# A change to a kernel

A Trainium2 kernel in raw Bass. Each change is traced through the code before it is run; then its result is given, and at the end why.

## The inputs

From the reference program:

~~~python
kernel_name = 'mk_gnn_resnorm_d1_gnn_r8_f4eb6c'
_drawn_inputs = setup_inputs
def setup_inputs(seed: int=0):
    np.random.seed(seed)
    _w = jnp.asarray
    def _rec_inputs():
        import jax
        import jax.numpy as jnp
        _gk = jax.random.key(seed)
        x = -0.0005121 + 1.001 * jax.random.normal(jax.random.fold_in(_gk, 1), (12500, 64), jnp.float32)
        src = jax.random.randint(jax.random.fold_in(_gk, 2), (200000,), 0, 12500, jnp.int32)
        dst = jnp.minimum((12500 * jax.random.uniform(jax.random.fold_in(_gk, 3), (200000,)) ** 2.0).astype(jnp.int32), 99999)
        _o = jnp.argsort(dst, stable=True)
        src = src[_o]
        dst = dst[_o]
        edge_attr_32 = 0.000216709 + 1.00012 * jax.random.normal(jax.random.fold_in(_gk, 12), (200000, 32), jnp.float32)
        return (x, src, dst, edge_attr_32)
    x, src, dst, edge_attr_32 = _rec_inputs()
    def _L0_gnn_setup():
        import jax, jax.numpy as jnp
        import numpy as np
        N_NODES = 6250
        N_EDGES = 100000
        D_NODE = 64
        D_EDGE = 32
        D_HID = 128
        def _mlp(x, W1, b1, W2, b2):
            return jax.nn.relu(x @ W1 + b1) @ W2 + b2
        key = jax.random.key(seed)
        ks = jax.random.split(key, 12)
        inp = {'nodes': jax.random.normal(ks[0], (N_NODES, D_NODE), dtype=jnp.float32), 'row': jax.random.randint(ks[1], (N_EDGES,), 0, N_NODES, dtype=jnp.int32), 'col': jax.random.randint(ks[2], (N_EDGES,), 0, N_NODES, dtype=jnp.int32), 'edge_features': jax.random.normal(ks[3], (N_EDGES, D_EDGE), dtype=jnp.float32)}
        d_in_msg = 2 * D_NODE + D_EDGE
        inp['mW1'] = jax.random.normal(ks[4], (d_in_msg, D_HID), dtype=jnp.float32) / np.sqrt(d_in_msg)
        inp['mb1'] = jnp.zeros((D_HID,), dtype=jnp.float32)
        inp['mW2'] = jax.random.normal(ks[5], (D_HID, D_NODE), dtype=jnp.float32) / np.sqrt(D_HID)
        inp['mb2'] = jnp.zeros((D_NODE,), dtype=jnp.float32)
        d_in_upd = 2 * D_NODE
        inp['uW1'] = jax.random.normal(ks[6], (d_in_upd, D_HID), dtype=jnp.float32) / np.sqrt(d_in_upd)
        inp['ub1'] = jnp.zeros((D_HID,), dtype=jnp.float32)
        inp['uW2'] = jax.random.normal(ks[7], (D_HID, D_NODE), dtype=jnp.float32) / np.sqrt(D_HID)
        inp['ub2'] = jnp.zeros((D_NODE,), dtype=jnp.float32)
        return inp
    _L0_gnn_all = _L0_gnn_setup()
    _L0_gnn_in = {k: v for k, v in _L0_gnn_all.items() if k in ('mW1', 'mb1', 'mW2', 'mb2', 'uW1', 'ub1', 'uW2', 'ub2')}
    del _L0_gnn_all
    return {'x': x, 'src': src, 'dst': dst, 'edge_attr_32': edge_attr_32, 'L0_gnn_mW1': _L0_gnn_in['mW1'], 'L0_gnn_mb1': _L0_gnn_in['mb1'], 'L0_gnn_mW2': _L0_gnn_in['mW2'], 'L0_gnn_mb2': _L0_gnn_in['mb2'], 'L0_gnn_uW1': _L0_gnn_in['uW1'], 'L0_gnn_ub1': _L0_gnn_in['ub1'], 'L0_gnn_uW2': _L0_gnn_in['uW2'], 'L0_gnn_ub2': _L0_gnn_in['ub2']}
def setup_inputs(seed=0):
    import zlib
    import numpy as np
    out = dict(_drawn_inputs(seed))
    spreads = {'L0_gnn_mb1': (0.0, 0.1),
     'L0_gnn_mb2': (0.0, 0.1),
     'L0_gnn_ub1': (0.0, 0.311),
     'L0_gnn_ub2': (0.0, 0.1)}
    factors = {}
    for name, (base, spread) in spreads.items():
        noise = np.random.default_rng([zlib.crc32(name.encode()), seed]).standard_normal(out[name].shape)
        drawn = base * np.exp(spread * noise) if base else spread * noise
        out[name] = jnp.asarray(drawn.astype(out[name].dtype))
    for name, factor in factors.items():
        out[name] = (out[name] * factor).astype(out[name].dtype)
    return out
~~~

## The kernel

This version passes the check below. Parts that the changes do not touch are left out, as marked.

~~~python
import concourse.bass as bass
from concourse import mybir
from contextlib import ExitStack
N_NODES = 12500
N_EDGES = 200000
D = 64
DE = 32
DH = 128
P = 128
TPG = 4
GE = TPG * P
UNROLL = 8
GROUPS = -(-N_EDGES // (GE * UNROLL)) * UNROLL
ITERS = GROUPS // UNROLL
EDGES = GROUPS * GE
TILES = GROUPS * TPG
GPP = 4
GROWS = GROUPS // GPP
G_END = -(-N_EDGES // GE)
T_END = -(-N_EDGES // P)
WIN = 96
BLOCKS = -(-N_NODES // P)
NODES = BLOCKS * P
LAST_BASE = NODES - WIN
RING = 4
KX = D + DE + 1
TRASH = NODES
AGG_ROWS = NODES + P
AGG_W = DH + 1
CB = 7
CHUNKS = BLOCKS // CB
CN = CB * P
CW = CB * D
HALF = CN // 2
UPD_LAP = ITERS - CHUNKS + 1
TB = 4
TSTEPS = -(-BLOCKS // TB)
TSLOTS = 5
EPS = 1e-5
assert EDGES == TILES * P and GROWS * GPP == GROUPS and CHUNKS * CB == BLOCKS
assert (ITERS - 1) * UNROLL < G_END <= GROUPS and 2 * GPP == UNROLL and TSTEPS % TSLOTS == 0
def build(nc, x_rows, x_t, src_first, src_all, dst_groups, dst_tiles, edge_t,
# ... lines 43 to 46 left out
    ALU = mybir.AluOpType
    ACT = mybir.ActivationFunctionType
    X = mybir.AxisListType.X
    ds = bass.ds
    ET = mybir.EngineType
    ctx = ExitStack()
    with ctx:
        def sb(name, shape, dt=f32):
            return ctx.enter_context(nc.sbuf_tensor(name, shape, dt))
        def sem(name):
            return ctx.enter_context(nc.semaphore(name))
        def dram(name, shape, dt=f32):
            return nc.dram_tensor(name, shape, dt, kind="Internal").ap()
        table = dram("dst_table", (NODES, DH))
# ... lines 61 to 63 left out
        lag_dram = dram("window_lag", (GROUPS,))
        agg_dram = dram("agg_rows", (AGG_ROWS, AGG_W))
        ident = sb("ident", [P, P])
        iota_i = sb("iota_i", [P, WIN], i32)
        iota = sb("iota", [P, WIN])
        ones_bf = sb("ones_bf", [P, P], bf16)
        eps = sb("eps", [P, 1])
        w_xe = sb("w_xe", [KX, DH])
        w_dst = sb("w_dst", [D, DH])
# ... lines 73 to 79 left out
        xc = sb("xc", [P, NODES])
        resid = sb("resid", [P, BLOCKS * D])
# ... lines 82 to 84 left out
        rel = sb("rel", [P, TILES])
# ... lines 86 to 96 left out
        spread = sb("spread", [GROWS, GPP])
        xg = sb("xg", [P, UNROLL, TPG * D])
        xe = sb("xe", [KX, RING, GE])
        win_tab = sb("win_tab", [WIN, RING, DH])
        oh = sb("oh", [P, RING, TPG * WIN])
        oh_t = sb("oh_t", [WIN, 2, GE])
        hid = sb("hid", [P, 2, TPG * DH])
        dst_g = resid[0:GROWS, 0:GPP * GE].bitcast(i32)
        dst_g_real = resid[0:GROWS, GPP * GE:2 * GPP * GE]
        base_all = resid[:, 2 * GPP * GE:2 * GPP * GE + GROUPS]
        tab_out = [hid[:, 0, :], hid[:, 1, :]] + [resid[:, BLOCKS * D - (n + 1) * TB * DH:][:, 0:TB * DH]
                                                  for n in range(TSLOTS - 2)]
        upd_h = dst_i[:, 0:CN].bitcast(f32)
        upd_sq = dst_i[:, CN:CN + CW].bitcast(f32)
        banks = [ctx.enter_context(nc.psum_tensor(f"bank{i}", [P, 512], f32)) for i in range(8)]
        ps_x, ps_h, ps_a, ps_o = banks[0:2], banks[2:4], banks[4:6], banks[6]
# ... lines 113 to 116 left out
        s_wmsg = sem("s_wmsg")
        s_wdst = sem("s_wdst")
        s_wupd = sem("s_wupd")
        s_xt = [sem(f"s_xt{n}") for n in range(4)]
        s_const = sem("s_const")
        s_iota = sem("s_iota")
        s_ident = sem("s_ident")
        s_iotaf = sem("s_iotaf")
        s_zero_dve = sem("s_zero_dve")
        s_zero_act = sem("s_zero_act")
        s_zero_w2 = sem("s_zero_w2")
        s_one_row = sem("s_one_row")
# ... lines 129 to 131 left out
        s_back = sem("s_back")
        s_flag = sem("s_flag")
        s_rel = sem("s_rel")
        s_lag = sem("s_lag")
        s_tab_mm = sem("s_tab_mm")
        s_tab_cp = sem("s_tab_cp")
        s_tab_st = [sem(f"s_tab_st{n}") for n in range(TSLOTS)]
        s_gathered = [sem(f"s_gathered{i}") for i in range(UNROLL)]
        s_edge = [sem(f"s_edge{i}") for i in range(RING)]
        s_wtab = [sem(f"s_wtab{i}") for i in range(RING)]
        s_idx = sem("s_idx")
        s_opened = sem("s_opened")
        s_xt_mm = sem("s_xt_mm")
        s_xe = sem("s_xe")
        s_oh = sem("s_oh")
        s_oht_mm = sem("s_oht_mm")
# ... lines 148 to 168 left out
        s_out = sem("s_out")
        def wait(eng, s, n):
            if not isinstance(n, int) or n > 0:
                eng.wait_ge(s, n)
        def gather(pool, g, k, tiles=TPG):
            wait(pool, s_idx, g - UNROLL + 1)
            pool.sem_inc(s_opened, 1)
            for j in range(tiles):
                c = k * TPG + j
                pool.indirect_dma_start(
                    out=xg[:, k, j * D:(j + 1) * D], out_offset=None, in_=x_rows,
                    in_offset=bass.IndirectOffsetOnAxis(ap=slot_idx[:, c:c + 1], axis=0),
                ).then_inc(s_gathered[k], 16)
        def load_operands(sp, g, k, base):
            r = k % RING
            wait(sp, s_h, g - RING + 1)
            sp.dma_start(xe[D:D + DE, r, :], edge_t[:, ds(g * GE, GE)]).then_inc(s_edge[r], 16)
            sp.dma_start(win_tab[:, r, :], table[ds(base, WIN), :]).then_inc(s_wtab[r], 16)
        def transpose_x(pe, g, k, lap):
            q = k % 2
            missing = G_END * TPG - T_END if isinstance(g, int) and g == G_END - 1 else 0
            wait(pe, s_gathered[k], (lap + 1) * 16 * TPG - 16 * missing)
            wait(pe, s_xe, g - 1)
            for m in range(TPG // 2):
                last = nc.tensor.transpose(ps_x[q][:, m * P:(m + 1) * P],
                                           xg[:, k, m * 2 * D:(m + 1) * 2 * D], ident[:, :])
            last.then_inc(s_xt_mm, 1)
        def transpose_oh(pe, g, k):
            r = k % RING
            wait(pe, s_oh, g + 1)
            wait(pe, s_oht, g)
            for j in range(TPG):
                last = nc.tensor.transpose(ps_o[0:WIN, j * P:(j + 1) * P],
                                           oh[:, r, j * WIN:(j + 1) * WIN], ident[:, :])
            last.then_inc(s_oht_mm, 1)
        def hidden(pe, g, k, lap):
            q, r = k % 2, k % RING
            n = lap * (UNROLL // RING) + k // RING + 1
            wait(pe, s_xe, g + 1)
            wait(pe, s_edge[r], n * 16)
            wait(pe, s_wtab[r], n * 16)
            wait(pe, s_oht, g + 1)
            wait(pe, s_relu, g - 1)
            for j in range(TPG):
                o = ps_h[q][:, j * DH:(j + 1) * DH]
                nc.tensor.matmul(o, xe[:, r, j * P:(j + 1) * P], w_xe[:, :], start=True, stop=False)
                last = nc.tensor.matmul(o, oh_t[:, q, j * P:(j + 1) * P], win_tab[:, r, :],
                                        start=False, stop=True)
            last.then_inc(s_h, 1)
        def aggregate(pe, g, k):
            q, r = k % 2, k % RING
            wait(pe, s_relu, g + 1)
            wait(pe, s_added, g - 1)
            for j in range(TPG):
                nc.tensor.matmul(ps_a[q][:, 0:WIN], hid[:, q, j * DH:(j + 1) * DH],
                                 oh[:, r, j * WIN:(j + 1) * WIN], start=(j == 0), stop=(j == TPG - 1))
            half = oh[:, r, :].bitcast(bf16).rearrange("p (n two) -> p n two", two=2)
            for j in range(TPG):
                last = nc.tensor.matmul(ps_a[q][:, WIN:2 * WIN], ones_bf[:, :],
                                        half[:, j * WIN:(j + 1) * WIN, 1],
                                        start=(j == 0), stop=(j == TPG - 1))
            last.then_inc(s_agg, 1)
        def copy_x(g, k):
            act = nc.scalar
            q, r = k % 2, k % RING
            wait(act, s_xt_mm, g + 1)
            wait(act, s_h, g - RING + 1)
            to = xe[0:D, r, :].rearrange("p (m t e) -> p m t e", t=2, e=P)
            for t in range(2):
                of = ps_x[q][t * D:(t + 1) * D, 0:GE // 2].rearrange("p (m e) -> p m e", e=P)
                last = act.activation(to[:, :, t, :], of, ACT.Copy)
            last.then_inc(s_xe, 1)
        def relu(g, k):
            act = nc.scalar
            q = k % 2
            wait(act, s_h, g + 1)
            wait(act, s_agg, g - 1)
            act.activation(hid[:, q, :], ps_h[q][:, :], ACT.Relu).then_inc(s_relu, 1)
        def one_hot(g, k):
            dve = nc.vector
            r = k % RING
            wait(dve, s_agg, g - RING + 1)
            grid = [P, TPG, WIN]
            dve.tensor_tensor(oh[:, r, :].rearrange("p (j w) -> p j w", w=WIN),
# ... lines 253 to 255 left out
        def copy_oh(g, k):
            dve = nc.vector
            q = k % 2
            wait(dve, s_oht_mm, g + 1)
            wait(dve, s_h, g - 1)
            dve.tensor_copy(oh_t[:, q, :], ps_o[0:WIN, :]).then_inc(s_oht, 1)
        def next_indices(g, k):
            dve = nc.vector
            wait(dve, s_xt_mm, g + 1)
            dve.tensor_copy(slot_idx[:, k * TPG:(k + 1) * TPG],
                            src_idx[:, ds((g + UNROLL) * TPG, TPG)]).then_inc(s_idx, 1)
        def add_window(g, k, base):
            dve = nc.vector
            q = k % 2
            wait(dve, s_agg, g + 1)
            wait(dve, s_added, g)
            to, cnt = agg_t[:, ds(base, WIN)], xc[D:P, ds(base, WIN)]
            dve.tensor_tensor(to, ps_a[q][:, 0:WIN], to, ALU.add)
            dve.tensor_tensor(cnt, ps_a[q][D:P, WIN:2 * WIN], cnt, ALU.add).then_inc(s_added, 1)
        def window_bases(eng, start, n):
            return nc.values_load_multi_w_load_instructions(
                base_row[0:1, ds(start, n)], engines=(eng,), min_val=0, max_val=LAST_BASE,
                skip_runtime_bounds_check_because="the chip clamps them to this range")[1]
        quarters = [n * TB * P for n in (0, 3, 9, 16)] + [NODES]
        def table_stored(eng):
            for n in range(TSLOTS):
                eng.wait_ge(s_tab_st[n], TSTEPS // TSLOTS * 16)
        def laps(eng, lap, open_update, chunk):
            lap(0, None)
            with eng.Fori(1, UPD_LAP) as i:
# ... lines 286 to 298 left out
        def all_chunks(eng, chunk):
            with eng.Fori(0, CHUNKS - 1) as c:
                chunk(c)
            chunk(CHUNKS - 1)
        def exists(g):
            return not isinstance(g, int) or g < G_END
        def windows_fit(eng, body, other):
            eng.wait_ge(s_flag, 2)
            widest = eng.value_load(path[0:1, 0:1], min_val=0, max_val=NODES)
            with eng.If(widest < WIN):
                body()
            with eng.Else():
                other()
# ... lines 312 to 345 left out
        DVE_STEPS = 4
        def general_pool():
# ... lines 348 to 356 left out
            with pool.Fori(0, T_END) as t:
                pool.wait_ge(t_step, t * DVE_STEPS + 1)
                pool.sem_inc(s_opened, 1)
                pool.indirect_dma_start(
                    out=g_x[:, 0:D], out_offset=None, in_=x_rows,
                    in_offset=bass.IndirectOffsetOnAxis(ap=g_si, axis=0)).then_inc(t_gat, 16)
                pool.indirect_dma_start(
                    out=g_tab, out_offset=None, in_=table,
                    in_offset=bass.IndirectOffsetOnAxis(ap=g_di, axis=0)).then_inc(t_gat, 16)
                pool.wait_ge(t_out, t + 1)
                pool.sem_inc(s_opened, 1)
# ... lines 368 to 370 left out
        def general_sync():
            sp = nc.sync
            half = AGG_ROWS * AGG_W // P // 2
            rows = agg_dram.rearrange("(p r) w -> p (r w)", p=P)
            sp.wait_ge(s_zero_act, 1)
            at = 0
            for n in (half, rows.shape[1] - half):
                sp.dma_start(rows[:, at:at + n], agg_t[:, 0:n]).then_inc(t_init, 16)
                at += n
            with sp.Fori(0, T_END) as t:
                sp.wait_ge(t_step, t * DVE_STEPS + 1)
                sp.dma_start(g_xe[D:D + DE, :], edge_t[:, ds(t * P, P)]).then_inc(t_edge, 16)
            sp.wait_ge(t_scat, T_END * 16)
            with sp.Fori(0, BLOCKS) as b:
                sp.wait_ge(t_bcp, b + 1)
                sp.dma_start(g_back, agg_dram[ds(b * P, P), :]).then_inc(t_rows, 16)
        def general_tensor():
            pe = nc.tensor
            pe.wait_ge(t_zero, 1)
            with pe.Fori(0, T_END) as t:
                pe.wait_ge(t_gat, (t + 1) * 32)
                pe.wait_ge(t_step, t * DVE_STEPS + 2)
                nc.tensor.transpose(ps_x[0][:, 0:P], g_x, ident[:, :])
                nc.tensor.transpose(ps_o[:, 0:P], g_dbc, ident[:, :]).then_inc(t_tr, 1)
                pe.wait_ge(t_xe, t + 1)
                pe.wait_ge(t_edge, (t + 1) * 16)
                nc.tensor.matmul(ps_h[0][:, 0:DH], g_xe, w_xe[:, :],
                                 start=True, stop=True).then_inc(t_h, 1)
                pe.wait_ge(t_same, t + 1)
                pe.wait_ge(t_relu, t + 1)
                nc.tensor.matmul(ps_a[0][:, 0:AGG_W], g_same, g_h,
                                 start=True, stop=True).then_inc(t_sum, 1)
            with pe.Fori(0, BLOCKS) as b:
                pe.wait_ge(t_cbc, b + 1)
                nc.tensor.transpose(ps_x[0][:, 0:P], g_back[:, 0:DH], ident[:, :])
                nc.tensor.transpose(ps_o[:, 0:P], g_cbc, ident[:, :]).then_inc(t_btr, 1)
        def general_scalar():
            act = nc.scalar
            with act.Fori(0, T_END) as t:
                act.wait_ge(t_tr, t + 1)
                act.activation(g_xe[0:D, :], ps_x[0][0:D, 0:P], ACT.Copy).then_inc(t_xe, 1)
                act.wait_ge(t_pre, t + 1)
                act.activation(g_h[:, 0:DH], g_pre, ACT.Relu).then_inc(t_relu, 1)
        def general_vector():
# ... lines 415 to 421 left out
            with dve.Fori(0, T_END) as t:
                at = t * DVE_STEPS
                dve.tensor_copy(g_si, src_idx[:, ds(t, 1)])
                dve.tensor_copy(g_dcol, dst_i[:, ds(t, 1)])
                dve.tensor_copy(g_di, dst_i[:, ds(t, 1)]).then_inc(t_step, 1)
                dve.wait_ge(t_step, at + 1)
                dve.tensor_copy(g_dbc, g_dcol.to_broadcast([P, P])).then_inc(t_step, 1)
                dve.wait_ge(t_tr, t + 1)
                dve.tensor_scalar(g_same, ps_o[:, 0:P], g_dcol, None, ALU.is_equal).then_inc(t_same, 1)
                dve.wait_ge(t_h, t + 1)
                dve.tensor_tensor(g_pre, ps_h[0][:, 0:DH], g_tab, ALU.add).then_inc(t_pre, 1)
                dve.wait_ge(t_same, t + 1)
                dve.tensor_tensor(g_earlier, g_same, g_low, ALU.mult).then_inc(t_step, 1)
                dve.wait_ge(t_step, at + 3)
                dve.reduce_max(g_scr[:, 0:1], g_earlier, X).then_inc(t_step, 1)
                dve.wait_ge(t_step, at + 4)
                general_row(dve, t)
                dve.wait_ge(t_sum, t + 1)
                dve.tensor_copy(g_sum, ps_a[0][:, 0:AGG_W]).then_inc(t_out, 1)
                dve.wait_ge(t_scat, (t + 1) * 16)
            with dve.Fori(0, BLOCKS) as b:
# ... lines 443 to 445 left out
                dve.tensor_copy(agg_t[:, ds(b * P, P)], ps_x[0][:, 0:P])
                dve.tensor_copy(xc[D:P, ds(b * P, P)], ps_o[D:P, 0:P]).then_inc(t_bcp, 1)
            dve.wait_ge(t_bcp, BLOCKS + 1)
        t_row = sem("t_row")
        trash_f = sb("trash_f", [P, 1])
        trash_i = sb("trash_i", [P, 1], i32)
        def general_row(dve, t):
            dve.tensor_tensor(g_scr[:, 1:2], trash_f[:, :], g_dcol, ALU.subtract).then_inc(t_row, 1)
            dve.wait_ge(t_row, t * 2 + 1)
            dve.tensor_tensor(g_scr[:, 2:3], g_scr[:, 1:2], g_scr[:, 0:1], ALU.mult).then_inc(t_row, 1)
            dve.wait_ge(t_row, t * 2 + 2)
            dve.tensor_tensor(g_to, g_scr[:, 2:3], g_dcol, ALU.add)
# ... lines 458 to 460 left out
        def half_of(t, c, h):
            return t[:, ds(c * CN + h * HALF, HALF)]
        def rows_of(c):
            return resid[:, ds(c * CW, CW)]
        def blocks(ap):
            return ap.rearrange("p (b d) -> p b d", d=D)
        def bank_of(alone, n):
            return banks[n] if alone else banks[7]
# ... lines 469 to 490 left out
        def dve_c2(c):
            y = blocks(rows_of(c))
            nc.vector.tensor_tensor(y, y, c2_rows[:, None, :].to_broadcast([P, CB, D]), ALU.add
                                    ).then_inc(s_c2, 1)
        def dve_stack(c, h, alone):
            dve = nc.vector
            dve.wait_ge(s_m1, c * 2 + h + 1)
            cnt = xc[D:P, ds(c * CN + h * HALF, HALF)]
            dve.scalar_tensor_tensor(cnt, cnt, b2_col[D:P, 0:1], bank_of(alone, h)[D:P, 0:HALF],
                                     ALU.mult, ALU.add).then_inc(s_u, 1)
        def act_relu(c, h, alone):
            act = nc.scalar
            act.wait_ge(s_m2, c * 2 + h + 1)
            act.activation(upd_h[:, h * HALF:(h + 1) * HALF], bank_of(alone, 2 + h)[:, 0:HALF], ACT.Relu,
                           bias=c1_col[:, 0:1]).then_inc(s_hu, 1)
# ... lines 506 to 518 left out
        def act_square(c):
            act = nc.scalar
            act.wait_ge(s_dev, c + 1)
            act.activation(upd_sq, rows_of(c), ACT.Square).then_inc(s_sq, 1)
        def dve_variance(c):
            dve = nc.vector
            dve.wait_ge(s_sq, c + 1)
            dve.reduce_sum(st_var, blocks(upd_sq), X).then_inc(s_var, 1)
        def act_deviation(c):
            act = nc.scalar
            act.wait_ge(s_var, c + 1)
            act.activation(st_std, st_var, ACT.Sqrt, bias=eps[:, 0:1], scale=1.0 / D).then_inc(s_std, 1)
# ... lines 531 to 538 left out
        def act_store(c):
# ... lines 540 to 547 left out
            act.dma_start(out[ds(c * CN, whole * P), :].rearrange("(b p) d -> p b d", p=P),
                          blocks(rows_of(c))[:, 0:whole, :]).then_inc(s_out, 16)
        def pe_chunk(c):
            for h in range(2):
                pe_m1(c, h, True)
            for h in range(2):
                pe_m2(c, h, True)
            pe_m3(c, True)
# ... lines 556 to 570 left out
        def _(pool):
            pool.iota(iota_i[:, :], pattern=[[1, WIN]], base=0, channel_multiplier=0).then_inc(s_iota, 1)
            pool.memset(ident[:, :], 0.0).then_inc(s_ident, 1)
            pool.wait_ge(s_ident, 1)
            pool.affine_select(out=ident[:, :], in_=ident[:, :], compare_op=ALU.not_equal, fill=1.0,
                               base=0, pattern=[[-1, P]], channel_multiplier=1).then_inc(s_ident, 1)
            pool.iota(trash_i[:, :], pattern=[[0, 1]], base=TRASH, channel_multiplier=1).then_inc(s_iota, 1)
            pool.iota(lag_i[:, :], pattern=[[0, 1]], base=(1 - UPD_LAP) * CN, channel_multiplier=CN // 2
                      ).then_inc(s_iota, 1)
            pool.wait_ge(s_first, 16)
            for k in range(UNROLL):
                gather(pool, k, k)
            def windowed():
                with pool.Fori(1, ITERS - 1) as i:
                    for k in range(UNROLL):
                        gather(pool, i * UNROLL + k, k)
                for g in range((ITERS - 1) * UNROLL, G_END):
                    gather(pool, g, g % UNROLL, min(TPG, T_END - g * TPG))
            windows_fit(pool, windowed, general_pool)
        @block.sync
        def _(sp):
            sp.dma_start(slot_idx[:, :], src_first).then_inc(s_first, 16)
            sp.dma_start(dst_g, dst_groups).then_inc(s_dstg, 16)
            sp.dma_start(w_xe[0:D, :], mw1[0:D, :]).then_inc(s_wmsg, 16)
            sp.dma_start(w_xe[D:D + DE, :], mw1[2 * D:2 * D + DE, :]).then_inc(s_wmsg, 16)
            sp.dma_start(w_xe[D + DE:KX, :], mb1[None, :]).then_inc(s_wmsg, 16)
            sp.wait_ge(s_win, 5)
            for to, of in ((base_f_dram, base_f), (spread_dram, spread), (lag_dram, lag), (base_i_dram, base_i)):
                sp.dma_start(to.rearrange("(p g) -> p g", g=GPP), of[:, :]).then_inc(s_scratch, 16)
            sp.wait_ge(s_scratch, 64)
            sp.dma_start(base_all, base_f_dram[None, :].to_broadcast([P, GROUPS])).then_inc(s_back, 16)
            sp.dma_start(spread_row[:, :], spread_dram[None, :]).then_inc(s_back, 16)
            sp.dma_start(lag_row[:, :], lag_dram[None, :]).then_inc(s_back, 16)
            sp.dma_start(base_row[:, :], base_i_dram[None, :]).then_inc(s_back, 16)
            sp.dma_start(src_idx[:, 0:TILES], src_all).then_inc(s_src, 16)
            table_stored(sp)
            sp.wait_ge(s_back, 64)
            def load_update():
                main = BLOCKS - 1
                sp.wait_ge(s_zero_w2, 1)
                sp.dma_start(w2_pad[:, D:P], mw2).then_inc(s_wupd, 16)
                sp.dma_start(b2_col[D:P, :], mb2[:, None]).then_inc(s_wupd, 16)
                sp.dma_start(u1[:, :], uw1).then_inc(s_wupd, 16)
                sp.dma_start(c1_col[:, :], ub1[:, None]).then_inc(s_wupd, 16)
                sp.dma_start(u2[:, :], uw2).then_inc(s_wupd, 16)
                sp.dma_start(c2_rows[:, :], ub2[None, :].to_broadcast([P, D])).then_inc(s_wupd, 16)
                sp.wait_ge(s_flag, 2)
                sp.dma_start(resid[:, 0:main * D].rearrange("p (b d) -> p b d", d=D),
                             x_rows[0:main * P, :].rearrange("(b p) d -> p b d", p=P)
                             ).then_inc(s_wupd, 16)
                sp.dma_start(resid[0:N_NODES - main * P, main * D:], x_rows[main * P:, :]
                             ).then_inc(s_wupd, 16)
            def windowed():
                def lap(i, c=None):
                    bases = window_bases(ET.SP, i * UNROLL, UNROLL)
                    for k in range(UNROLL):
                        if exists(i * UNROLL + k):
                            load_operands(sp, i * UNROLL + k, k, bases[k])
                lap(0)
                load_update()
                with sp.Fori(1, ITERS - 1) as i:
                    lap(i)
                lap(ITERS - 1)
            def general():
                load_update()
                general_sync()
            windows_fit(sp, windowed, general)
        @block.scalar
        def _(act):
            act.dma_start(w_dst[:, :], mw1[D:2 * D, :]).then_inc(s_wdst, 16)
            for n in range(4):
                part = slice(quarters[n], quarters[n + 1])
                act.dma_start(xc[0:D, part], x_t[:, part]).then_inc(s_xt[n], 16)
            act.dma_start(dst_i[:, :], dst_tiles).then_inc(s_dstt, 16)
            act.memzero(agg_t[:, :]).then_inc(s_zero_act, 1)
            for n in range(TSTEPS + 1):
                if n < TSTEPS:
                    w = min(TB, BLOCKS - n * TB) * DH
                    act.wait_ge(s_tab_mm, n + 1)
                    if n >= TSLOTS:
                        act.wait_ge(s_tab_st[n % TSLOTS], n // TSLOTS * 16)
                    if n == 2:
                        act.wait_ge(s_flag, 2)
                    act.activation(tab_out[n % TSLOTS][:, 0:w], banks[n % 4][:, 0:w],
                                   ACT.Copy).then_inc(s_tab_cp, 1)
                if n > 0:
                    act.wait_ge(s_tab_cp, n)
                    nb = min(TB, BLOCKS - (n - 1) * TB)
                    act.dma_start(table[(n - 1) * TB * P:((n - 1) * TB + nb) * P, :].rearrange(
                                      "(b p) n -> p b n", p=P),
                                  tab_out[(n - 1) % TSLOTS][:, 0:nb * DH].rearrange(
                                      "p (b n) -> p b n", n=DH)).then_inc(s_tab_st[(n - 1) % TSLOTS], 16)
            def open_update():
                act.wait_ge(s_wupd, 128)
            def windowed():
                table_stored(act)
                copy_x(0, 0)
                def lap(i, c):
                    for k in range(UNROLL):
                        g = i * UNROLL + k
                        if c is not None and k == 7:
                            act_square(c)
                        if exists(g + 1):
                            copy_x(g + 1, (k + 1) % UNROLL)
                        if c is not None and k == 7:
                            act_deviation(c)
                        if exists(g):
                            relu(g, k)
                        if c is not None and k in (4, 5):
                            act_relu(c, k - 4, False)
                        if c is not None and k == 7:
                            act_store(c)
                laps(act, lap, open_update, act_chunk)
            def general():
                open_update()
                general_scalar()
                all_chunks(act, act_chunk)
            windows_fit(act, windowed, general)
            act.wait_ge(s_out, (CHUNKS + 1) * 16)
        @block.vector
        def _(dve):
# ... lines 692 to 696 left out
            dve.tensor_copy(iota[:, :], iota_i[:, :])
            dve.tensor_copy(trash_f[:, :], trash_i[:, :])
            dve.tensor_copy(lag_f[:, :], lag_i[:, :]).then_inc(s_iotaf, 1)
            dve.wait_ge(s_dstg, 16)
            dve.tensor_reduce(base_mn[:, :], dst_g.rearrange("p (g e) -> p g e", e=GE), X, ALU.min
                              ).then_inc(s_base, 1)
            dve.scalar_tensor_tensor(dst_g_real, dst_g, float(N_NODES), dst_g, ALU.is_lt, ALU.mult
# ... lines 704 to 707 left out
            dve.wait_ge(s_base, 2)
            dve.reduce_max(dst_mx[:, :], dst_g_real.rearrange("p (g e) -> p g e", e=GE), X).then_inc(s_win, 1)
            dve.wait_ge(s_win, 2)
            dve.tensor_copy(base_i[:, :], base_f[:, :]).then_inc(s_win, 1)
# ... lines 712 to 715 left out
            dve.wait_ge(s_dstt, 16)
            dve.wait_ge(s_back, 64)
            grid = [P, GROUPS, TPG]
            dve.tensor_tensor(rel[:, :].rearrange("p (g j) -> p g j", j=TPG),
                              dst_i[:, :].rearrange("p (g j) -> p g j", j=TPG),
                              base_all[:, :, None].to_broadcast(grid), ALU.subtract).then_inc(s_rel, 1)
            dve.reduce_max(path[:, 0:1], spread_row[:, :], X).then_inc(s_flag, 1)
            dve.tensor_scalar(lag_row[:, :], lag_row[:, :], 0.0, None, ALU.max).then_inc(s_lag, 1)
            dve.wait_ge(s_lag, 1)
            dve.reduce_max(path[:, 1:2], lag_row[:, :], X).then_inc(s_flag, 1)
            dve.memset(xc[D:P, :], 0.0).then_inc(s_zero_dve, 1)
            dve.memset(w2_pad[:, 0:D], 0.0).then_inc(s_zero_w2, 1)
            def open_update():
                dve.wait_ge(s_wupd, 128)
            def windowed():
                dve.wait_ge(s_rel, 1)
                dve.wait_ge(s_src, 16)
                one_hot(0, 0)
                one_hot(1, 1)
                copy_oh(0, 0)
                next_indices(0, 0)
                dve.wait_ge(s_zero_act, 1)
                dve.wait_ge(s_zero_dve, 1)
                def lap(i, c):
                    if isinstance(i, int) and i == 0:
                        bases = [None, None, *window_bases(ET.DVE, 0, UNROLL - 2)]
                    else:
                        bases = window_bases(ET.DVE, i * UNROLL - 2, UNROLL)
                    for k in range(UNROLL):
                        g = i * UNROLL + k
                        if exists(g + 2):
                            one_hot(g + 2, (k + 2) % UNROLL)
                        if exists(g + 1):
                            copy_oh(g + 1, (k + 1) % UNROLL)
                        if exists(g + 1 + UNROLL):
                            next_indices(g + 1, (k + 1) % UNROLL)
                        if not (isinstance(g, int) and g < 2):
                            add_window(g - 2, (k - 2) % UNROLL, bases[k])
                        if c is not None:
                            if k == 1:
                                dve_c2(c)
                            elif k in (2, 3):
                                dve_stack(c, k - 2, False)
                            elif k == 6:
                                dve_center(c, False)
                            elif k == 7:
                                dve_variance(c)
                                dve_normalize(c)
                    if isinstance(i, int) and i == ITERS - 1:
                        last = ITERS * UNROLL - 2
                        for g, base in zip(range(last, G_END), window_bases(ET.DVE, last, 2)):
                            add_window(g, g % UNROLL, base)
                laps(dve, lap, open_update, dve_chunk)
            def general():
                open_update()
                general_vector()
                all_chunks(dve, dve_chunk)
            windows_fit(dve, windowed, general)
        @block.tensor
        def _(pe):
            pe.wait_ge(s_wdst, 16)
            for n in range(TSTEPS):
                for q in range(4):
                    if n * TB <= quarters[q] // P < (n + 1) * TB:
                        pe.wait_ge(s_xt[q], 16)
                wait(pe, s_tab_cp, n - 3)
                for b in range(min(TB, BLOCKS - n * TB)):
                    at = (n * TB + b) * P
                    last = nc.tensor.matmul(banks[n % 4][:, b * DH:(b + 1) * DH], xc[0:D, at:at + P],
                                            w_dst[:, :], start=True, stop=True)
                last.then_inc(s_tab_mm, 1)
            def open_update():
                pe.wait_ge(s_wupd, 128)
            def begin():
                pe.wait_ge(s_ident, 2)
                pe.wait_ge(s_tab_cp, TSTEPS)
                pe.wait_ge(s_wmsg, 48)
                pe.wait_ge(s_one_row, 1)
                pe.wait_ge(s_const, 1)
            def windowed():
                begin()
                transpose_x(pe, 0, 0, 0)
                transpose_oh(pe, 0, 0)
                def lap(i, c):
                    for k in range(UNROLL):
                        g = i * UNROLL + k
                        if c is not None:
                            if k in (2, 3):
                                pe_m1(c, k - 2, False)
                            elif k in (4, 5):
                                pe_m2(c, k - 4, False)
                            elif k == 6:
                                pe_m3(c, False)
                        if exists(g + 1):
                            transpose_x(pe, g + 1, (k + 1) % UNROLL, i + (k + 1) // UNROLL)
                            transpose_oh(pe, g + 1, (k + 1) % UNROLL)
                        if exists(g):
                            hidden(pe, g, k, i)
                        if not (isinstance(g, int) and (g == 0 or g > G_END)):
                            aggregate(pe, g - 1, (k - 1) % UNROLL)
                laps(pe, lap, open_update, pe_chunk)
            def general():
                begin()
                open_update()
                general_tensor()
                all_chunks(pe, pe_chunk)
            windows_fit(pe, windowed, general)
def kernel(x, src, dst, edge_attr_32, L0_gnn_mW1, L0_gnn_mb1, L0_gnn_mW2, L0_gnn_mb2,
# ... lines 824 to 848 left out
    args = [nc.dram_tensor(name, a.shape, mybir.dt.from_np(a.dtype), kind="ExternalInput").ap()
            for name, a in arrays.items()]
    out = nc.dram_tensor("out", (N_NODES, D), mybir.dt.float32, kind="ExternalOutput").ap()
# ... lines 852 to 854 left out
~~~

## The check

Each version is built for the chip and then run in the instruction-level simulator with its race detector on. The run must end, and the outputs must be finite and agree with the reference within bounds. A version can fail by a data race, a semaphore race, a deadlock, NaN or inf, wrong values, a read of memory that it has not written, or a refusal by the build. The simulator fills memory that was never written with NaN and refuses most reads of bytes that still belong to an earlier tile.

## Change 1, to the kernel above

~~~diff
--- before.py
+++ after.py
@@ -64,6 +64,7 @@
         lag_dram = dram("window_lag", (GROUPS,))
         agg_dram = dram("agg_rows", (AGG_ROWS, AGG_W))
         ident = sb("ident", [P, P])
+        ident_bf = sb("ident_bf", [P, P], bf16)
         iota_i = sb("iota_i", [P, WIN], i32)
         iota = sb("iota", [P, WIN])
         ones_bf = sb("ones_bf", [P, P], bf16)
@@ -97,6 +98,7 @@
         spread = sb("spread", [GROWS, GPP])
         xg = sb("xg", [P, UNROLL, TPG * D])
         xe = sb("xe", [KX, RING, GE])
+        x_win = sb("x_win", [D, 2, WIN])
         win_tab = sb("win_tab", [WIN, RING, DH])
         oh = sb("oh", [P, RING, TPG * WIN])
         oh_t = sb("oh_t", [WIN, 2, GE])
@@ -104,7 +106,7 @@
         dst_g = resid[0:GROWS, 0:GPP * GE].bitcast(i32)
         dst_g_real = resid[0:GROWS, GPP * GE:2 * GPP * GE]
         base_all = resid[:, 2 * GPP * GE:2 * GPP * GE + GROUPS]
-        tab_out = [hid[:, 0, :], hid[:, 1, :]] + [resid[:, BLOCKS * D - (n + 1) * TB * DH:][:, 0:TB * DH]
+        tab_out = [hid[:, 0, :], hid[:, 1, :]] + [rel[:, n * TB * DH:(n + 1) * TB * DH]
                                                   for n in range(TSLOTS - 2)]
         upd_h = dst_i[:, 0:CN].bitcast(f32)
         upd_sq = dst_i[:, CN:CN + CW].bitcast(f32)
@@ -117,11 +119,13 @@
         s_wmsg = sem("s_wmsg")
         s_wdst = sem("s_wdst")
         s_wupd = sem("s_wupd")
-        s_xt = [sem(f"s_xt{n}") for n in range(4)]
+        s_resid = sem("s_resid")
+        s_xt = sem("s_xt")
         s_const = sem("s_const")
         s_iota = sem("s_iota")
         s_ident = sem("s_ident")
         s_iotaf = sem("s_iotaf")
+        s_ident_bf = sem("s_ident_bf")
         s_zero_dve = sem("s_zero_dve")
         s_zero_act = sem("s_zero_act")
         s_zero_w2 = sem("s_zero_w2")
@@ -138,9 +142,9 @@
         s_tab_st = [sem(f"s_tab_st{n}") for n in range(TSLOTS)]
         s_gathered = [sem(f"s_gathered{i}") for i in range(UNROLL)]
         s_edge = [sem(f"s_edge{i}") for i in range(RING)]
-        s_wtab = [sem(f"s_wtab{i}") for i in range(RING)]
         s_idx = sem("s_idx")
         s_opened = sem("s_opened")
+        s_picked = sem("s_picked")
         s_xt_mm = sem("s_xt_mm")
         s_xe = sem("s_xe")
         s_oh = sem("s_oh")
@@ -170,6 +174,8 @@
         def wait(eng, s, n):
             if not isinstance(n, int) or n > 0:
                 eng.wait_ge(s, n)
+        def upper_halves(ap):
+            return ap.bitcast(bf16).rearrange("p (n two) -> p n two", two=2)[:, :, 1]
         def gather(pool, g, k, tiles=TPG):
             wait(pool, s_idx, g - UNROLL + 1)
             pool.sem_inc(s_opened, 1)
@@ -179,34 +185,35 @@
                     out=xg[:, k, j * D:(j + 1) * D], out_offset=None, in_=x_rows,
                     in_offset=bass.IndirectOffsetOnAxis(ap=slot_idx[:, c:c + 1], axis=0),
                 ).then_inc(s_gathered[k], 16)
-        def load_operands(sp, g, k, base):
+        def load_edges(sp, g, k):
             r = k % RING
             wait(sp, s_h, g - RING + 1)
             sp.dma_start(xe[D:D + DE, r, :], edge_t[:, ds(g * GE, GE)]).then_inc(s_edge[r], 16)
-            sp.dma_start(win_tab[:, r, :], table[ds(base, WIN), :]).then_inc(s_wtab[r], 16)
         def transpose_x(pe, g, k, lap):
             q = k % 2
             missing = G_END * TPG - T_END if isinstance(g, int) and g == G_END - 1 else 0
             wait(pe, s_gathered[k], (lap + 1) * 16 * TPG - 16 * missing)
             wait(pe, s_xe, g - 1)
             for m in range(TPG // 2):
-                last = nc.tensor.transpose(ps_x[q][:, m * P:(m + 1) * P],
-                                           xg[:, k, m * 2 * D:(m + 1) * 2 * D], ident[:, :])
-            last.then_inc(s_xt_mm, 1)
+                nc.tensor.transpose(ps_x[q][:, m * P:(m + 1) * P],
+                                    xg[:, k, m * 2 * D:(m + 1) * 2 * D], ident[:, :])
+            wait(pe, s_picked, g + 1)
+            nc.tensor.matmul(ps_x[q][0:WIN, GE // 2:GE // 2 + DH], x_win[:, q, :], w_dst[:, :],
+                             start=True, stop=True).then_inc(s_xt_mm, 1)
         def transpose_oh(pe, g, k):
             r = k % RING
             wait(pe, s_oh, g + 1)
             wait(pe, s_oht, g)
+            half = upper_halves(oh[:, r, :])
             for j in range(TPG):
-                last = nc.tensor.transpose(ps_o[0:WIN, j * P:(j + 1) * P],
-                                           oh[:, r, j * WIN:(j + 1) * WIN], ident[:, :])
+                last = nc.tensor.matmul(ps_o[0:WIN, j * P:(j + 1) * P], half[:, j * WIN:(j + 1) * WIN],
+                                        ident_bf[:, :], start=True, stop=True)
             last.then_inc(s_oht_mm, 1)
         def hidden(pe, g, k, lap):
             q, r = k % 2, k % RING
             n = lap * (UNROLL // RING) + k // RING + 1
             wait(pe, s_xe, g + 1)
             wait(pe, s_edge[r], n * 16)
-            wait(pe, s_wtab[r], n * 16)
             wait(pe, s_oht, g + 1)
             wait(pe, s_relu, g - 1)
             for j in range(TPG):
@@ -222,10 +229,10 @@
             for j in range(TPG):
                 nc.tensor.matmul(ps_a[q][:, 0:WIN], hid[:, q, j * DH:(j + 1) * DH],
                                  oh[:, r, j * WIN:(j + 1) * WIN], start=(j == 0), stop=(j == TPG - 1))
-            half = oh[:, r, :].bitcast(bf16).rearrange("p (n two) -> p n two", two=2)
+            half = upper_halves(oh[:, r, :])
             for j in range(TPG):
                 last = nc.tensor.matmul(ps_a[q][:, WIN:2 * WIN], ones_bf[:, :],
-                                        half[:, j * WIN:(j + 1) * WIN, 1],
+                                        half[:, j * WIN:(j + 1) * WIN],
                                         start=(j == 0), stop=(j == TPG - 1))
             last.then_inc(s_agg, 1)
         def copy_x(g, k):
@@ -236,8 +243,13 @@
             to = xe[0:D, r, :].rearrange("p (m t e) -> p m t e", t=2, e=P)
             for t in range(2):
                 of = ps_x[q][t * D:(t + 1) * D, 0:GE // 2].rearrange("p (m e) -> p m e", e=P)
-                last = act.activation(to[:, :, t, :], of, ACT.Copy)
-            last.then_inc(s_xe, 1)
+                act.activation(to[:, :, t, :], of, ACT.Copy)
+            act.activation(win_tab[:, r, :], ps_x[q][0:WIN, GE // 2:GE // 2 + DH], ACT.Copy
+                           ).then_inc(s_xe, 1)
+        def pick_window(g, k, base):
+            q = k % 2
+            wait(nc.scalar, s_xt_mm, g - 1)
+            nc.scalar.activation(x_win[:, q, :], xc[0:D, ds(base, WIN)], ACT.Copy).then_inc(s_picked, 1)
         def relu(g, k):
             act = nc.scalar
             q = k % 2
@@ -276,7 +288,6 @@
             return nc.values_load_multi_w_load_instructions(
                 base_row[0:1, ds(start, n)], engines=(eng,), min_val=0, max_val=LAST_BASE,
                 skip_runtime_bounds_check_because="the chip clamps them to this range")[1]
-        quarters = [n * TB * P for n in (0, 3, 9, 16)] + [NODES]
         def table_stored(eng):
             for n in range(TSLOTS):
                 eng.wait_ge(s_tab_st[n], TSTEPS // TSLOTS * 16)
@@ -386,6 +397,14 @@
                 sp.dma_start(g_back, agg_dram[ds(b * P, P), :]).then_inc(t_rows, 16)
         def general_tensor():
             pe = nc.tensor
+            for n in range(TSTEPS):
+                wait(pe, s_tab_cp, n - 3)
+                for b in range(min(TB, BLOCKS - n * TB)):
+                    at = (n * TB + b) * P
+                    last = nc.tensor.matmul(banks[n % 4][:, b * DH:(b + 1) * DH], xc[0:D, at:at + P],
+                                            w_dst[:, :], start=True, stop=True)
+                last.then_inc(s_tab_mm, 1)
+            pe.wait_ge(s_tab_cp, TSTEPS)
             pe.wait_ge(t_zero, 1)
             with pe.Fori(0, T_END) as t:
                 pe.wait_ge(t_gat, (t + 1) * 32)
@@ -406,6 +425,22 @@
                 nc.tensor.transpose(ps_o[:, 0:P], g_cbc, ident[:, :]).then_inc(t_btr, 1)
         def general_scalar():
             act = nc.scalar
+            act.wait_ge(s_rel, 1)
+            for n in range(TSTEPS + 1):
+                if n < TSTEPS:
+                    w = min(TB, BLOCKS - n * TB) * DH
+                    act.wait_ge(s_tab_mm, n + 1)
+                    if n >= TSLOTS:
+                        act.wait_ge(s_tab_st[n % TSLOTS], n // TSLOTS * 16)
+                    act.activation(tab_out[n % TSLOTS][:, 0:w], banks[n % 4][:, 0:w],
+                                   ACT.Copy).then_inc(s_tab_cp, 1)
+                if n > 0:
+                    act.wait_ge(s_tab_cp, n)
+                    nb = min(TB, BLOCKS - (n - 1) * TB)
+                    act.dma_start(table[(n - 1) * TB * P:((n - 1) * TB + nb) * P, :].rearrange(
+                                      "(b p) n -> p b n", p=P),
+                                  tab_out[(n - 1) % TSLOTS][:, 0:nb * DH].rearrange(
+                                      "p (b n) -> p b n", n=DH)).then_inc(s_tab_st[(n - 1) % TSLOTS], 16)
             with act.Fori(0, T_END) as t:
                 act.wait_ge(t_tr, t + 1)
                 act.activation(g_xe[0:D, :], ps_x[0][0:D, 0:P], ACT.Copy).then_inc(t_xe, 1)
@@ -603,10 +638,7 @@
             sp.dma_start(lag_row[:, :], lag_dram[None, :]).then_inc(s_back, 16)
             sp.dma_start(base_row[:, :], base_i_dram[None, :]).then_inc(s_back, 16)
             sp.dma_start(src_idx[:, 0:TILES], src_all).then_inc(s_src, 16)
-            table_stored(sp)
-            sp.wait_ge(s_back, 64)
-            def load_update():
-                main = BLOCKS - 1
+            def load_weights():
                 sp.wait_ge(s_zero_w2, 1)
                 sp.dma_start(w2_pad[:, D:P], mw2).then_inc(s_wupd, 16)
                 sp.dma_start(b2_col[D:P, :], mb2[:, None]).then_inc(s_wupd, 16)
@@ -614,64 +646,64 @@
                 sp.dma_start(c1_col[:, :], ub1[:, None]).then_inc(s_wupd, 16)
                 sp.dma_start(u2[:, :], uw2).then_inc(s_wupd, 16)
                 sp.dma_start(c2_rows[:, :], ub2[None, :].to_broadcast([P, D])).then_inc(s_wupd, 16)
-                sp.wait_ge(s_flag, 2)
-                sp.dma_start(resid[:, 0:main * D].rearrange("p (b d) -> p b d", d=D),
-                             x_rows[0:main * P, :].rearrange("(b p) d -> p b d", p=P)
-                             ).then_inc(s_wupd, 16)
-                sp.dma_start(resid[0:N_NODES - main * P, main * D:], x_rows[main * P:, :]
-                             ).then_inc(s_wupd, 16)
+            def load_x(c):
+                if isinstance(c, int) and c == CHUNKS - 1:
+                    whole, rest = divmod(N_NODES - c * CN, P)
+                    sp.dma_start(resid[0:rest, (c * CB + whole) * D:(c * CB + whole + 1) * D],
+                                 x_rows[c * CN + whole * P:, :]).then_inc(s_resid, 16)
+                else:
+                    whole = CB
+                sp.dma_start(blocks(rows_of(c))[:, 0:whole, :],
+                             x_rows[ds(c * CN, whole * P), :].rearrange("(b p) d -> p b d", p=P)
+                             ).then_inc(s_resid, 16)
             def windowed():
-                def lap(i, c=None):
-                    bases = window_bases(ET.SP, i * UNROLL, UNROLL)
+                def lap(i):
                     for k in range(UNROLL):
                         if exists(i * UNROLL + k):
-                            load_operands(sp, i * UNROLL + k, k, bases[k])
+                            load_edges(sp, i * UNROLL + k, k)
                 lap(0)
-                load_update()
-                with sp.Fori(1, ITERS - 1) as i:
+                load_weights()
+                with sp.Fori(1, CHUNKS) as i:
+                    load_x(i - 1)
+                    lap(i)
+                load_x(CHUNKS - 1)
+                with sp.Fori(CHUNKS, ITERS - 1) as i:
                     lap(i)
                 lap(ITERS - 1)
             def general():
-                load_update()
+                load_weights()
+                with sp.Fori(0, CHUNKS - 1) as c:
+                    load_x(c)
+                load_x(CHUNKS - 1)
                 general_sync()
             windows_fit(sp, windowed, general)
         @block.scalar
         def _(act):
             act.dma_start(w_dst[:, :], mw1[D:2 * D, :]).then_inc(s_wdst, 16)
             for n in range(4):
-                part = slice(quarters[n], quarters[n + 1])
-                act.dma_start(xc[0:D, part], x_t[:, part]).then_inc(s_xt[n], 16)
+                part = slice(n * NODES // 4, (n + 1) * NODES // 4)
+                act.dma_start(xc[0:D, part], x_t[:, part]).then_inc(s_xt, 16)
             act.dma_start(dst_i[:, :], dst_tiles).then_inc(s_dstt, 16)
             act.memzero(agg_t[:, :]).then_inc(s_zero_act, 1)
-            for n in range(TSTEPS + 1):
-                if n < TSTEPS:
-                    w = min(TB, BLOCKS - n * TB) * DH
-                    act.wait_ge(s_tab_mm, n + 1)
-                    if n >= TSLOTS:
-                        act.wait_ge(s_tab_st[n % TSLOTS], n // TSLOTS * 16)
-                    if n == 2:
-                        act.wait_ge(s_flag, 2)
-                    act.activation(tab_out[n % TSLOTS][:, 0:w], banks[n % 4][:, 0:w],
-                                   ACT.Copy).then_inc(s_tab_cp, 1)
-                if n > 0:
-                    act.wait_ge(s_tab_cp, n)
-                    nb = min(TB, BLOCKS - (n - 1) * TB)
-                    act.dma_start(table[(n - 1) * TB * P:((n - 1) * TB + nb) * P, :].rearrange(
-                                      "(b p) n -> p b n", p=P),
-                                  tab_out[(n - 1) % TSLOTS][:, 0:nb * DH].rearrange(
-                                      "p (b n) -> p b n", n=DH)).then_inc(s_tab_st[(n - 1) % TSLOTS], 16)
             def open_update():
-                act.wait_ge(s_wupd, 128)
+                act.wait_ge(s_wupd, 96)
             def windowed():
-                table_stored(act)
+                act.wait_ge(s_xt, 64)
+                for g, base in zip(range(2), window_bases(ET.Activation, 0, 2)):
+                    pick_window(g, g, base)
                 copy_x(0, 0)
                 def lap(i, c):
+                    first = i * UNROLL + 2
+                    bases = window_bases(ET.Activation, first, min(UNROLL, G_END - first) if
+                                         isinstance(i, int) else UNROLL)
                     for k in range(UNROLL):
                         g = i * UNROLL + k
                         if c is not None and k == 7:
                             act_square(c)
                         if exists(g + 1):
                             copy_x(g + 1, (k + 1) % UNROLL)
+                        if exists(g + 2):
+                            pick_window(g + 2, (k + 2) % UNROLL, bases[k])
                         if c is not None and k == 7:
                             act_deviation(c)
                         if exists(g):
@@ -697,6 +729,8 @@
             dve.tensor_copy(iota[:, :], iota_i[:, :])
             dve.tensor_copy(trash_f[:, :], trash_i[:, :])
             dve.tensor_copy(lag_f[:, :], lag_i[:, :]).then_inc(s_iotaf, 1)
+            dve.wait_ge(s_ident, 2)
+            dve.tensor_copy(ident_bf[:, :], ident[:, :]).then_inc(s_ident_bf, 1)
             dve.wait_ge(s_dstg, 16)
             dve.tensor_reduce(base_mn[:, :], dst_g.rearrange("p (g e) -> p g e", e=GE), X, ALU.min
                               ).then_inc(s_base, 1)
@@ -726,7 +760,8 @@
             dve.memset(xc[D:P, :], 0.0).then_inc(s_zero_dve, 1)
             dve.memset(w2_pad[:, 0:D], 0.0).then_inc(s_zero_w2, 1)
             def open_update():
-                dve.wait_ge(s_wupd, 128)
+                dve.wait_ge(s_wupd, 96)
+                dve.wait_ge(s_resid, (CHUNKS + 1) * 16)
             def windowed():
                 dve.wait_ge(s_rel, 1)
                 dve.wait_ge(s_src, 16)
@@ -773,25 +808,16 @@
             windows_fit(dve, windowed, general)
         @block.tensor
         def _(pe):
-            pe.wait_ge(s_wdst, 16)
-            for n in range(TSTEPS):
-                for q in range(4):
-                    if n * TB <= quarters[q] // P < (n + 1) * TB:
-                        pe.wait_ge(s_xt[q], 16)
-                wait(pe, s_tab_cp, n - 3)
-                for b in range(min(TB, BLOCKS - n * TB)):
-                    at = (n * TB + b) * P
-                    last = nc.tensor.matmul(banks[n % 4][:, b * DH:(b + 1) * DH], xc[0:D, at:at + P],
-                                            w_dst[:, :], start=True, stop=True)
-                last.then_inc(s_tab_mm, 1)
             def open_update():
-                pe.wait_ge(s_wupd, 128)
+                pe.wait_ge(s_wupd, 96)
             def begin():
                 pe.wait_ge(s_ident, 2)
-                pe.wait_ge(s_tab_cp, TSTEPS)
                 pe.wait_ge(s_wmsg, 48)
+                pe.wait_ge(s_wdst, 16)
+                pe.wait_ge(s_xt, 64)
                 pe.wait_ge(s_one_row, 1)
                 pe.wait_ge(s_const, 1)
+                pe.wait_ge(s_ident_bf, 1)
             def windowed():
                 begin()
                 transpose_x(pe, 0, 0, 0)
~~~

### Trace

**Step 1. The hunks in order.**
- `ident_bf` (bf16 [128,128]) and `x_win` ([64,2,96]) are added.
- `tab_out` slots 2 to 4 move from the tail of `resid` to `rel`.
- `s_resid`, `s_ident_bf` and `s_picked` are added, `s_xt` becomes one semaphore, and `s_wtab` goes.
- `load_edges` no longer loads `win_tab`.
- `transpose_x` gains a matmul into `ps_x[q][0:96, 256:384]`.
- `transpose_oh` becomes a bf16 matmul against `ident_bf`.
- `copy_x` copies `win_tab`; `pick_window` fills `x_win` on ScalarE.
- Table building moves into the general path.
- SP drops its `table_stored` and `s_back` waits. The `resid` load is split into `load_x(c)`.
- `open_update` waits 96, and on VectorE also `s_resid` at 240.
- VectorE writes `ident_bf`; the tensor `begin` waits change.

**Step 2. Constants.** GROUPS=392, ITERS=49, G_END=391, T_END=1563, TILES=1568, BLOCKS=98, NODES=12544, CHUNKS=14, CN=896, CW=448, UPD_LAP=36, TSTEPS=25. `resid` is 98*64=6272 columns wide. New SBUF is 256+768 bytes per partition, a small growth.

**Step 3. Which path runs?** `dst` is 12500*u², sorted. Near u=1 one group of 512 edges spans about 2*12500*512/200000 = 64 nodes, below WIN=96, so the windowed path is expected. In the general path `rel` slots end at 3*512=1536, within 1568, and ScalarE waits for `s_rel`. The gather's table waits in `general_pool` are partly left out.

**Step 4. Does ps_x hold both results safely?** The transposes fill columns 0:256 and the matmul 256:384, within 512. Its `start=True` clears written-bits, not data, as the Trainium skill's PSUM page states, and nothing accumulates on the transposes. `copy_x(g-2)` is awaited by `wait(pe, s_xe, g - 1)`. Matmuls complete in program order, so `s_xt_mm` on the last one covers the transposes. Shapes: K=64, M=96, N=128, fp32, legal.

**Step 5. x_win and win_tab reuse.** `pick_window(2)` waits `s_xt_mm>=1`, so matmul 0 has read slot 0. `pick_window(10)` waits 9, so matmul 8 is done. `copy_x(4)` rewrites `win_tab` slot 0 after `s_h>=1`, hence after `hidden(0)`. `hidden(g)` waits `s_xe>=g+1`, raised by the ScalarE copy of `win_tab`. These rings are ordered.

**Step 6. Can ScalarE and TensorE lock?** ScalarE starts with picks 0 and 1, then `copy_x(0)`. In trip g it issues `copy_x(g+1)`, `pick_window(g+2)`, `relu(g)`. TensorE issues `transpose_x(g+1)`, which needs pick g+1 from the earlier trip, then `hidden(g)`. For g=0: `transpose_x(1)` needs picked>=2, present; `copy_x(1)` follows; pick 2 needs `s_xt_mm>=1`. At g=390 there is no next group. In the update laps at k=7, `act_square` precedes pick g+2, which TensorE needs only in its following k=0; its `pe_m3` came at k=6, so no printed cycle appears. The bodies of `pe_m3` and `dve_center` are left out.

**Step 7. Bases on ScalarE.** Lap 0 loads 2..9. Loop lap 47 loads 378..385. Lap 48 has first=386 and loads min(8,5)=5 values, used for k=0..4; at k=5 `exists(391)` is false before `bases[k]` is evaluated. ScalarE has no direct `s_back` wait, but `windows_fit` waits `s_flag>=2`, raised by VectorE after `dve.wait_ge(s_back, 64)`. `xc[0:D]` is covered by `act.wait_ge(s_xt, 64)`, all four loads. VectorE writes only `xc[D:P]`.

**Step 8. The bf16 one-hot.** The upper half of fp32 1.0 is 0x3F80, bf16 1.0, and zero stays zero. The product with identity is an exact transpose [96,128]. `ident_bf` is written after `dve.wait_ge(s_ident, 2)` and awaited by `pe.wait_ge(s_ident_bf, 1)`. Each quarter is one closed matmul.

**Step 9. Load timing and counts for resid.** The old contents (`dst_g`, `dst_g_real`, `base_all`) end at column 2*2048+392=4488. VectorE reads them before the `s_flag` increments, and SP waits for 2 of those. `load_x(0..12)` issue one DMA each and `load_x(13)` two: 15*16=240, equal to `(CHUNKS + 1) * 16`. The six weight loads give 96. SP issues the last chunk before lap 14, ahead of update lap 36.

**Step 10. Are all bytes of resid written?** For c=13, `divmod(12500 - 11648, 128)` is (6, 84). The DMAs write blocks 91..96 on all partitions and block 97 only on `resid[0:84, 6208:6272]`. Who writes partitions 84..127 of those 64 columns?

Before the change the loads also skipped them, but `tab_out` slot 2 was `resid[:, 5760:6272]`, on all 128 partitions. ScalarE wrote its full 512 columns at n=2, 7, 12, 17 and 22, leaving finite data there. Now slot 2 is `rel[:, 0:512]`, and the windowed path builds no table. The other printed aliases stop at column 4488. No printed instruction ahead of the update chunks writes `resid[84:128, 6208:6272]`.

**Step 11. Is that corner read?** `dve_c2(c)` takes `y = blocks(rows_of(c))`, which is `resid[:, ds(c * CW, CW)]`, and adds `c2_rows` over `[P, CB, D]`. With c=13 it covers columns 5824:6272 on 128 partitions, the 44 by 64 unwritten corner included. `act_square` likewise reads `rows_of(c)` on all partitions. The call sequence in `dve_chunk` is left out, but `all_chunks` and the asserted chunk count show chunk 13 uses the same helpers. The Vector initialisation lines are partly left out; the diff adds no memset of `resid` there. NaN would stay in rows 84..127, which belong to nodes past 12499 and are not output rows, so the output values could be right while the read itself is of unwritten memory.

**Step 12. Weighing.** Rings, counts and bases close. The remaining fault does not depend on schedule: the removed table staging was the only printed writer of the tail block's padding rows ahead of the update chunks, and the last chunk's `dve_c2` reads them. The forecast is a read of never-written memory at the last update chunk, with NaN on the way as the nearest alternative name. An initialisation in an unseen line is the main route to a pass.

Verdict before the run: it reads memory that it has not written, or goes out of bounds (chance of passing: 17 in 100).

### Result

The version read memory that it had not written, or went out of bounds.

~~~text
RuntimeError: Attempt to read data for sbuf tensor resid (id: 22) accessed memory that's partially uninitialized
~~~

## Trying a fix

Steps 10 and 11 found this. The message names `resid` as partially uninitialized, matching `resid[84:128, 6208:6272]`; its 22 is the tensor's id, and no instruction is shown. Both paths need that block cleared on VectorE, ordered before SP's 84-row load, since the load itself overwrites part.

~~~diff
--- before.py
+++ after.py
@@ -130,4 +130,5 @@
         s_zero_act = sem("s_zero_act")
         s_zero_w2 = sem("s_zero_w2")
+        s_zero_pad = sem("s_zero_pad")
         s_one_row = sem("s_one_row")
         s_win = sem("s_win")
@@ -641,4 +642,5 @@
             def load_weights():
                 sp.wait_ge(s_zero_w2, 1)
+                sp.wait_ge(s_zero_pad, 1)
                 sp.dma_start(w2_pad[:, D:P], mw2).then_inc(s_wupd, 16)
                 sp.dma_start(b2_col[D:P, :], mb2[:, None]).then_inc(s_wupd, 16)
@@ -760,4 +762,5 @@
             dve.memset(xc[D:P, :], 0.0).then_inc(s_zero_dve, 1)
             dve.memset(w2_pad[:, 0:D], 0.0).then_inc(s_zero_w2, 1)
+            dve.memset(resid[:, (BLOCKS - 1) * D:], 0.0).then_inc(s_zero_pad, 1)
             def open_update():
                 dve.wait_ge(s_wupd, 96)
~~~

The memset gives all 128 rows of columns 6208:6272 a value, clear of the aliases that end at 4488. It starts at partition 0. SP waits for it in `load_weights`, before every `load_x`, so the 84 real rows land afterwards, and `s_resid` at 240 carries that order back to VectorE. One semaphore is added and no old count changes. The remaining risk is a fault that the read hid, in the last chunk or the left-out helpers. Chance of passing: 85 in 100.

The patched version passed the check.

The run confirms that, once block 97 of `resid` is written, no later fault shows in the simulator; it was not run on a chip. The patch cures the fault and keeps the whole change. It asks for somewhat more order than needed: the weight loads and earlier chunks wait for a memset that only the 84-row load needs, so `load_x(CHUNKS - 1)` could wait instead. Nor must the write be on VectorE: a `pool.memset`, ordered in the same way, would do as well. If, as step 3 expects, the windowed path ran, the general path stays unproven.

## Why change 1 failed

The deciding rule comes from the check and the message: bytes that nothing has written may not be read by an instruction such as `dve_c2`'s `tensor_tensor`, even when no output depends on them. Before the change, the full-height copies into `tab_out` slot 2 met that rule for the corner by accident of placement. That `dve_c2` is the first reader is likely, since the order in `dve_chunk` is left out.

On a chip the corner would hold stale bytes. The printed helpers work row by row, and rows 84 to 127 are nodes past 12499 with no output row, so likely only the checker objects (not run; `dve_center` and part of `act_store` are left out).

The trace in hindsight. The forecast was right. Step 10 decided it by asking who writes partitions 84 to 127 of the last 64 columns; step 11 supplied the reader. Step 11 leaned on the left-out `dve_chunk`. Its doubt about an unseen initialisation of `resid` is settled by the message together with the patched version, which adds a write only to block 97 and an order for it: nothing wrote the corner. If the windowed path ran, the rings and counts of steps 4 to 9 are supported by the patched version, which keeps those lines, in the simulator only.

To carry over. When a change moves or drops a write to a buffer, such as one through a staging alias, list the bytes that only that write reached, for example the padding partitions of a partial last block, and check whether any instruction still reads them.
